# A change to a kernel

A Trainium2 kernel in raw Bass. Each change is traced through the code before it is run; then its result is given, and at the end why.

## The kernel

This version passes the check below. Parts that the changes do not touch are left out, as marked.

~~~python
import itertools
from contextlib import ExitStack
import concourse.bass as bass
import numpy as np
from concourse import mybir
F32 = mybir.dt.float32
F32R = mybir.dt.float32r
BF16 = mybir.dt.bfloat16
ALU = mybir.AluOpType
ACT = mybir.ActivationFunctionType
AX = mybir.AxisListType
P = 128
HI, LO = 0, 1
PASSES = ((HI, HI), (HI, LO), (LO, HI))
D = 512
C = D // P
H = 16
HD = D // H
HG = P // HD
G = H // HG
F = 128
TB = 512
TT = TB // P
KEYS = 154
KREM = KEYS - P
KPAD = 32
E = 8
# ... lines 28 to 31 left out
UNIT = 2 * C * FE + FT * D
# ... lines 33 to 46 left out
def x3_slot(stage, n):
    first = UNIT + n % X3_SLOTS * X3_PART
# ... lines 49 to 55 left out
        self.jobs, self.banks, self.n = jobs, banks, len(jobs)
        self.n_act = sum(a for _, a, _ in jobs)
# ... lines 58 to 66 left out
def constants():
    ident = np.eye(P, dtype=np.float32)
    quad = np.arange(P) // HD
    key = np.arange(P) % HD
    mask = (quad[:, None] == np.arange(HG)).astype(np.float32)
    mask_keys = mask * (key < KREM)[:, None]
    one_col = np.zeros((P, G, HD), np.float32)
    rem_ones = np.zeros((P, G, P), np.float32)
    spread = np.zeros((P, G, P), np.float32)
    for g in range(G):
        one_col[:, g, g] = 1
        for p in range(P):
# ... lines 79 to 96 stand in the diff
    BLK = a["x"].shape[1] // TB
    NBLK = NB * BLK
# ... lines 99 to 101 left out
    q_dram = nc.dram_tensor("q_scratch", [NBLK, 2, HD, H * TB], F32).ap()
    x1_dram = nc.dram_tensor("x1_scratch", [NBLK, P, TT * D], F32).ap()
    xq_dram = nc.dram_tensor("xq_scratch", [NBLK, 2, P, C * TB], F32).ap()
    x3_dram = nc.dram_tensor("x3_scratch", [NBLK, P, C * TB], F32).ap()
    with ExitStack() as whole:
# ... lines 107 to 109 left out
        with ExitStack() as linear:
            kv_w = linear.enter_context(nc.sbuf_tensor("kv_w", [P, NB, H, HD], F32))
            ks_w = linear.enter_context(nc.sbuf_tensor("ks_w", [P, NB, H, HD], F32))
# ... lines 113 to 124 left out
def project(nc, a, NBLK, BLK, x_blk, q_dram, ident, f_w, k3, q_in, kv_w, ks_w, half, stage):
    NB = NBLK // BLK
    STEPS = G * TT
    LAST = NBLK - 1
# ... lines 129 to 133 left out
    def body_jobs(i):
        m, jobs = i + 1, []
# ... lines 136 to 149 left out
    def plan(i):
        units = [(key, n) for key in body_jobs(i) for n in range(length(key))]
        steps = []
        for g in range(G):
            part = units[len(units) * g // G:len(units) * (g + 1) // G]
            pieces = []
            for key, group in itertools.groupby(part, lambda unit: unit[0]):
                ns = [n for _, n in group]
# ... lines 158 to 163 left out
    JOBS = [(0, "T", t) for t in range(TT)]
# ... lines 165 to 168 left out
    ACT_AT, DVE_AT, n_act, n_dve = {}, {}, 0, 0
    for key in JOBS:
        n_act += key[1] in ("T", "Q", "K", "V")
        n_dve += key[1] != "V"
        ACT_AT[key], DVE_AT[key] = n_act, n_dve
    with ExitStack() as ctx:
        def sb(name, shape, dt=F32):
            return ctx.enter_context(nc.sbuf_tensor("pr_" + name, shape, dt))
        def sem(name):
            return ctx.enter_context(nc.semaphore("pr_" + name))
# ... lines 179 to 196 left out
        f_in, next_in, const_in, const_set = sem("f_in"), sem("next_in"), sem("const_in"), sem("const_set")
# ... lines 198 to 210 left out
        with nc.Block() as block:
            @block.sync
            def _(sp):
                def load_x(m):
                    if m:
                        sp.wait_ge(filled, POS[(m - 1, "T", TT - 1)] + 1)
                    sp.dma_start(x[:], x_blk[m]).then_inc(x_in, 16)
# ... lines 218 to 355 left out
                def norm(m, t):
                    dve.wait_ge(rstd_set, m + 1)
                    nc.vector.tensor_scalar(x[:, t], x[:, t], mv[:, t, 0:1], rstd[:, t:t + 1],
                                            ALU.subtract, ALU.mult).then_inc(xn_set, 1)
# ... lines 360 to 530 left out
def attend_linear(nc, a, NBLK, BLK, x_blk, q_dram, x1_dram, xq_dram, ident, f_w, q3, q_in, kv_w, ks_w, half, stage):
    SLOTS, PER, QSLOTS, HBANKS, BANKS = 8, 2, 8, 3, 3
# ... lines 533 to 546 left out
    JOBS = []
# ... lines 548 to 554 left out
    with ExitStack() as ctx:
        def sb(name, shape, dt=F32):
            return ctx.enter_context(nc.sbuf_tensor("li_" + name, shape, dt))
        def sem(name):
            return ctx.enter_context(nc.semaphore("li_" + name))
        wo = sb("wo", [P, 2, C, D], F32R)
        wq = sb("wq", [P, 2, C, D], F32R)
        spread = sb("spread", [P, G, P], F32R)
# ... lines 563 to 579 left out
        bank = [ctx.enter_context(nc.psum_tensor(f"li_bank{n}", [P, 512], F32)) for n in range(BANKS)]
        p_num = ctx.enter_context(nc.psum_tensor("li_p_num", [P, 512], F32))
        p_den = ctx.enter_context(nc.psum_tensor("li_p_den", [P, 512], F32))
        const_in, next_in, spread_set = sem("const_in"), sem("next_in"), sem("spread_set")
# ... lines 584 to 595 left out
        xb_set, stats_set, aggr_set = sem("xb_set"), sem("stats_set"), sem("aggr_set")
# ... lines 597 to 607 left out
        with nc.Block() as block:
            @block.sync
            def _(sp):
                def load_q(b, g):
                    sp.wait_ge(h_full, H * (b - 1) + HG * (g + 1))
                    load_group(sp, q_dram, b, g, q3, q_in[g])
# ... lines 614 to 678 left out
                def take_num(b, g):
                    act.wait_ge(num_full, G * b + g + 1)
                    if b:
                        act.wait_ge(norm_lo, G * (b - 1) + g + 1)
                    nc.scalar.copy(num[:, g], p_num[:]).then_inc(num_taken, 1)
# ... lines 684 to 691 left out
                def reciprocal_high(i, n):
                    cols = slice(n * TB // 2, (n + 1) * TB // 2)
                    act.wait_ge(recip_set, 2 * i + n + 1)
                    nc.scalar.copy(rec[:, HI, cols], den[:, 1, cols]).then_inc(rec_hi, 1)
                def normalised(i, g):
                    if g == 0:
                        act.wait_ge(o_full, TT * i) if i else None
                    act.wait_ge(r_taken, G * i + g + 1)
                    nc.scalar.copy(u_att[:, HI, g], num[:, g]).then_inc(norm_hi, 1)
                def turned(i, t):
                    if t == 0 and i:
                        act.wait_ge(xq_full, G * i)
                    act.wait_ge(t_full, TT * i + t + 1)
                    nc.scalar.copy(u_ln[:, HI, :, t * P:(t + 1) * P],
                                   bank_of(i, "T", t)[:].rearrange("p (c n) -> p c n", c=C)).then_inc(turn_hi, 1)
# ... lines 707 to 770 left out
            def _(dve):
# ... lines 772 to 775 left out
                def normalise(i, g):
                    dve.wait_ge(num_taken, G * i + g + 1)
                    dve.wait_ge(r_full, G * i + g + 1)
                    nc.vector.tensor_tensor(num[:, g], num[:, g], bank_of(i, "R", g)[:], ALU.mult).then_inc(r_taken, 1)
                def add_out(i, t):
# ... lines 781 to 783 left out
                    nc.vector.tensor_tensor(x[:, t], x[:, t], bank_of(i, "O", t)[:], ALU.add).then_inc(o_taken, 1)
# ... lines 785 to 791 left out
                def norm(i, t):
                    n = TT * i + t
                    dve.wait_ge(rstd_set, n + 1)
                    if n >= 2:
                        dve.wait_ge(t_full, n - 1)
                    nc.vector.tensor_scalar(xn[:, t % 2], x[:, t], mv[:, t, 0:1], rstd[:, t:t + 1],
                                            ALU.subtract, ALU.mult).then_inc(xn_set, 1)
                def turned(i, t):
                    part = slice(t * P, (t + 1) * P)
                    dve.wait_ge(turn_hi, TT * i + t + 1)
                    nc.vector.tensor_tensor(u_ln[:, LO, :, part], bank_of(i, "T", t)[:].rearrange("p (c n) -> p c n", c=C),
                                            u_ln[:, HI, :, part].bitcast(F32), ALU.subtract).then_inc(turn_lo, 1)
# ... lines 804 to 816 left out
                def query(m, g):
                    dve.wait_ge(xq_hi, G * m + g + 1)
                    nc.vector.scalar_tensor_tensor(xq[:, g % 2, LO], bank_of(m, "XQ", g)[:], bq[:, g:g + 1],
                                                   xq[:, g % 2, HI].bitcast(F32), ALU.add, ALU.subtract)\
                        .then_inc(xq_taken, 1)
                def slot(i, s, ahead, now, behind):
                    first, second = [(lambda h=h: head(i + 1, h)) if ahead else (lambda: None)
                                     for h in range(PER * s, PER * (s + 1))]
                    if i == -1 and s == SLOTS - 1:
                        dve.wait_ge(const_in, 48)
                        nc.vector.tensor_copy(spread[:], spread_raw).then_inc(spread_set, 1)
                    if s == 1 and now:
                        reciprocal(i, 1)
                    if s == 6 and now:
# ... lines 831 to 855 stand in the diff
                        dve.wait_ge(wo_hi, 1)
# ... lines 857 to 870 left out
            def _(pe):
                def bank_free(key):
                    n = POS[key] - BANKS
                    if n >= 0:
                        m, kind, index = JOBS[n]
# ... lines 876 to 883 left out
                def attend_group(b, g):
                    n = G * b + g
                    pe.wait_ge(qp_set, H * b + HG * (g + 1))
                    slot_of = lambda j: qp[:, (HG * n + j) % QSLOTS]
# ... lines 888 to 899 left out
                def spread_out(i, g):
# ... lines 901 to 904 left out
                        mm = nc.tensor.matmul(bank_of(i, "R", g)[:], spread[:, g], rec[:, s], start=(s == HI),
                                              stop=(s == LO))
# ... lines 907 to 916 left out
                        mm = nc.tensor.matmul(bank_of(i, "O", t)[:], u_att[:, s, g, t * P:(t + 1) * P], wo[:, m, g],
                                              start=(n == 0), stop=(n == MM - 1))
                    if hi == MM:
                        mm.then_inc(o_full, 1)
                def transposes(i, t):
                    bank_free((i, "T", t))
                    pe.wait_ge(xn_set, TT * i + t + 1)
                    for c in range(C):
                        mm = nc.tensor.transpose(bank_of(i, "T", t)[:, c * P:(c + 1) * P], xn[:, t % 2, c * P:(c + 1) * P],
                                                 ident[:])
                    mm.then_inc(t_full, 1)
# ... lines 928 to 940 left out
                def slot(i, s, ahead, now, behind):
                    for h in range(PER * s, PER * (s + 1) if ahead else 0):
                        head(i + 1, h)
                    for job in PLAN[s]:
# ... lines 945 to 947 left out
                        {"XQ": queries, "ND": attend_group, "R": spread_out, "O": out_proj, "T": transposes}[job[0]](
                            m, *job[1:])
                turns(slot)
def attend_cross(nc, a, NB, BLK, x1_dram, xq_dram, x2_dram, x3_dram, ident, half, stage):
    SU = HG + 1
    SLOTS = 2 * SU
    NBLK = NB * BLK
# ... lines 955 to 1006 stand in the diff
        rem_ones = sb("rem_ones", [P, G, P])
        spread = sb("spread", [P, G, P], F32R)
# ... lines 1009 to 1012 left out
        q3 = sb("q3", [ROWS, QRING, HG, TB], F32R)
        u = sb("u", [P, 2, C, TB], F32R)
        xn = sb("xn", [P, 2, D])
        ring = sb("ring", [P, SLOTS, TB])
# ... lines 1017 to 1025 left out
        mxt = sb("mxt", [H, TB], F32R)
        CTXW = P + KPAD + P
        ctx_t = sb("ctx_t", [P, C, CTXW])
        bv = sb("bv", [P, D])
        bank = [ctx.enter_context(nc.psum_tensor(f"cr_bank{n}", [P, 512], F32)) for n in range(BANKS)]
        s_bank = [ctx.enter_context(nc.psum_tensor(f"cr_s_bank{n}", [P, 512], F32)) for n in range(SBANKS)]
# ... lines 1032 to 1039 stand in the diff
        filled, dve_read, act_read, s_full, s_read = (sem("filled"), sem("dve_read"), sem("act_read"), sem("s_full"),
                                                      sem("s_read"))
        heads_used, num_full, num_taken = sem("heads_used"), sem("num_full"), sem("num_taken")
        den_full, den_set, rec_set, recip_set = sem("den_full"), sem("den_set"), sem("rec_set"), sem("recip_set")
        rec_hi = sem("rec_hi")
        norm_hi, norm_lo, mx_in = sem("norm_hi"), sem("norm_lo"), sem("mx_in")
# ... lines 1046 to 1059 stand in the diff
            return (G * i + g) % QRING
        with nc.Block() as block:
            @block.sync
            def _(sp):
                def load_context(b):
                    sp.dma_start(ctx_t[:], a["ctxT"][b].rearrange("(c p) n -> p c n", p=P)).then_inc(ctx_in, 16)
                def load_q(i, g):
                    n = G * i + g
                    if n >= QRING:
                        sp.wait_ge(s_full, SU * (n - QRING + 1))
                    src = xq_dram[i].rearrange("s (j d) (g t) -> s d g j t", j=HG, g=G)
                    for r, s in enumerate((HI, LO, HI)):
# ... lines 1072 to 1089 stand in the diff
                    sp.wait_ge(act_read, ACT_AT[(i, "T", TT - 1)])
                    sp.dma_start(x3_dram[i], x3[:].rearrange("p g t -> p (g t)")).then_inc(x3_out, 16)
                def load_x(i):
                    if i:
                        sp.wait_ge(x2_out, 16 * i)
                        sp.wait_ge(xn_set, TT * i)
                    sp.dma_start(x[:].rearrange("p t d -> p (t d)"), x1_dram[i]).then_inc(x_in, 16)
                load_context(0)
# ... lines 1098 to 1123 stand in the diff
                        sp.dma_start(stage[:, 0:UNIT], a["units"][0]).then_inc(next_in, 16)
                        sp.wait_ge(v_set, 2 * NB)
# ... lines 1126 to 1134 stand in the diff
                sp.wait_ge(next_in, 16 * (1 + X3_SLOTS))
                sp.wait_ge(x2_out, 16 * NBLK)
                sp.wait_ge(x3_out, 16 * NBLK)
# ... lines 1138 to 1148 stand in the diff
                    cols = slice(n * TB // 2, (n + 1) * TB // 2)
# ... lines 1150 to 1152 left out
                def add_bias(i, t):
                    if t == 0:
                        pool.wait_ge(x_in, 16 * (i + 1))
                    nc.gpsimd.tensor_tensor(x[:, t], x[:, t], bias[:], ALU.add).then_inc(xb_set, 1)
                pool.wait_ge(spread_set, 1)
# ... lines 1158 to 1173 left out
            def _(act):
                def context(b, groups=range(G)):
# ... lines 1176 to 1181 left out
                def weights(i, g, lo=0, hi=SU):
# ... lines 1183 to 1188 left out
                    for j in range(lo, hi):
                        act.wait_ge(s_full, SU * n + j + 1)
                        nc.scalar.activation(ring[:, SU * (n % 2) + j], s_bank[(SU * n + j) % SBANKS][:], ACT.Exp,
                                             scale=float(HD) ** -0.5).then_inc(s_read, 1)
                def take_num(i, g):
                    act.wait_ge(num_full, G * i + g + 1)
                    if i:
                        act.wait_ge(norm_lo, G * (i - 1) + g + 1)
                    nc.scalar.copy(num[:, g], p_num[g % 2][:]).then_inc(num_taken, 1)
                def reciprocal_high(i, n):
                    cols = slice(n * TB // 2, (n + 1) * TB // 2)
                    act.wait_ge(recip_set, 2 * i + n + 1)
                    nc.scalar.copy(rec[:, HI, cols], den[:, 1, cols]).then_inc(rec_hi, 1)
                def normalised(i, groups=range(G)):
# ... lines 1203 to 1210 stand in the diff
                        nc.scalar.copy(x3[:, :, t * P:(t + 1) * P],
                                       bank_of(i, "T", t)[:].rearrange("p (c n) -> p c n", c=C)).then_inc(act_read, 1)
                def maxima_out(i):
                    act.wait_ge(filled, POS[(i, "MT")] + 1)
                    if i:
                        act.wait_ge(mx_in, 16 * G * i)
                    nc.scalar.copy(mxt[:], bank_of(i, "MT")[0:H, :]).then_inc(act_read, 1)
                    act.wait_ge(act_read, ACT_AT[(i, "MT")])
# ... lines 1219 to 1224 left out
                for i in range(NBLK):
                    if i == 0:
                        context(0)
# ... lines 1228 to 1259 stand in the diff
                        normalised(i - 1, (2, 3))
                        weights(i, 2, 4, SU)
# ... lines 1262 to 1272 stand in the diff
                normalised(NBLK - 1)
# ... lines 1274 to 1281 stand in the diff
                            .then_inc(dve_read, 1)
                def context_values(b):
                    dve.wait_ge(filled, POS[(b, "CV", 0)] + 1)
                    nc.vector.tensor_tensor(v_w[:, b], bank_of(b, "CV", 0)[:], bv[:], ALU.add).then_inc(dve_read, 1)
                    dve.wait_ge(filled, POS[(b, "CV", 1)] + 1)
                    nc.vector.tensor_tensor(v_tmp, bank_of(b, "CV", 1)[:], bv[:], ALU.add).then_inc(dve_read, 1)
                    dve.wait_ge(dve_read, DVE_AT[(b, "CV", 1)])
                    nc.vector.tensor_tensor(v_rem[:, b, 0:2], v_tmp[:, 0:D // 2].rearrange("p (g j d) -> p g j d", g=2, j=HG),
                                            mask_keys(), ALU.mult).then_inc(v_set, 1)
                    nc.vector.tensor_tensor(v_rem[:, b, 2:4], v_tmp[:, D // 2:D].rearrange("p (g j d) -> p g j d", g=2, j=HG),
                                            mask_keys(), ALU.mult).then_inc(v_set, 1)
                def mask_keys():
                    return small[:, HG:2 * HG].rearrange("p (g j d) -> p g j d", g=1, d=1).broadcast_to([P, 2, HG, HD])
                def maximum(i, g, n):
# ... lines 1296 to 1302 left out
                    src = bank_of(i, "MX", g, n)[:, 0:len(pieces) * KEYS].rearrange("p (n k) -> p n k", k=KEYS)
# ... lines 1304 to 1307 left out
                def maxima(units):
                    for i, _, g, n in units:
                        maximum(i, g, n)
                def divide(i):
# ... lines 1312 to 1314 left out
                    for n in range(2):
                        cols = slice(n * TB // 2, (n + 1) * TB // 2)
                        nc.vector.reciprocal(den[:, 1, cols], den[:, 0, cols]).then_inc(recip_set, 1)
                def normalise(i):
                    for g in range(G):
                        dve.wait_ge(num_taken, G * i + g + 1)
                        dve.wait_ge(filled, POS[(i, "R", g)] + 1)
# ... lines 1322 to 1331 stand in the diff
                    nc.vector.tensor_copy(pause[:], half[:, 0:1])
# ... lines 1333 to 1335 left out
                def norm(i, t):
                    dve.wait_ge(rstd_set, TT * i + t + 1)
                    if t >= 2:
                        dve.wait_ge(filled, POS[(i, "T", t - 2)] + 1)
                    nc.vector.tensor_scalar(xn[:, t % 2], x[:, t], mv[:, t, 0:1], rstd[:, t:t + 1],
                                            ALU.subtract, ALU.mult).then_inc(xn_set, 1)
                dve.wait_ge(w_hi, 1)
                nc.vector.tensor_tensor(wo[:, LO], wo_raw, wo[:, HI].bitcast(F32), ALU.subtract).then_inc(w_lo, 1)
# ... lines 1344 to 1403 stand in the diff
                def bank_free(*key):
                    n = POS[key] - BANKS
                    if n >= 0 and n in ON_ACT:
                        pe.wait_ge(act_read, ACT_AT[JOBS[n]])
                    elif n >= 0:
                        pe.wait_ge(dve_read, DVE_AT[JOBS[n]])
                def context_keys(b, g):
                    if g == 0:
                        pe.wait_ge(ctx_in, 16 * (b + 1))
                    bank_free(b, "CK", g)
                    for c in range(C):
                        mm = nc.tensor.matmul(bank_of(b, "CK", g)[:, 0:KW], wk[:, c, g * P:(g + 1) * P],
                                              ctx_t[:, c, 0:KW], start=(c == 0), stop=(c == C - 1))
                    mm.then_inc(filled, 1)
                def context_values(b, n):
                    bank_free(b, "CV", n)
                    for c in range(C):
                        mm = nc.tensor.matmul(bank_of(b, "CV", n)[:], ctx_t[:, c, n * KW:n * KW + P], wv[:, c],
                                              start=(c == 0), stop=(c == C - 1))
                    mm.then_inc(filled, 1)
                def maximum(i, g, n):
# ... lines 1425 to 1428 left out
                    if g == 0 and n == 0 and i % BLK == 0:
# ... lines 1430 to 1436 stand in the diff
                    for i, _, g, n in units:
                        maximum(i, g, n)
                def turn_maxima(i):
                    bank_free(i, "MT")
                    pe.wait_ge(dve_read, DVE_AT[(i, "MX", G - 1, MU - 1)])
                    for t in range(TT):
                        mm = nc.tensor.transpose(bank_of(i, "MT")[:, t * P:(t + 1) * P], mxp[:, t], ident[:])
                    mm.then_inc(filled, 1)
# ... lines 1445 to 1461 stand in the diff
                    score(i, g, 1)
                    maxima(units[0:2])
                    score(i, g, 2)
                    score(i, g, 3)
                    maxima(units[2:4])
                    score(i, g, 4)
                    maxima(units[4:6])
                def slot(i, g, j):
                    return ring[:, SU * ((G * i + g) % 2) + j]
                def dens_heads(i, g):
                    pe.wait_ge(s_read, SU * (G * i + g) + HG)
# ... lines 1473 to 1496 left out
                def attend(i, g):
# ... lines 1498 to 1503 left out
                def spread_out(i):
# ... lines 1505 to 1507 left out
                            mm = nc.tensor.matmul(bank_of(i, "R", g)[:, cols], spread[:, g], rec[:, s, cols],
                                                  start=(s == HI), stop=(s == LO), skip_group_check=True)
# ... lines 1510 to 1528 left out
                        mm = nc.tensor.matmul(bank_of(i, "O", t)[:], u[:, s, g, t * P:(t + 1) * P], wo[:, m, g],
                                              start=(n == 0), stop=(n == 3 * G - 1))
                    if hi == 3 * G:
                        mm.then_inc(filled, 1)
                def transposes(i, t):
                    bank_free(i, "T", t)
                    pe.wait_ge(xn_set, TT * i + t + 1)
                    for c in range(C):
                        mm = nc.tensor.transpose(bank_of(i, "T", t)[:, c * P:(c + 1) * P],
                                                 xn[:, t % 2, c * P:(c + 1) * P], ident[:])
                    mm.then_inc(filled, 1)
                def out_tile(i, t, units):
                    out_proj(i, t, 0, 6)
                    maxima(units)
# ... lines 1543 to 1571 stand in the diff
                        dens_heads(i - 1, G - 1)
                        score(i, 0, 2)
                        score(i, 0, 3)
# ... lines 1575 to 1619 stand in the diff
                    out_tile(NBLK - 1, t, [])
                for t in range(TT):
                    transposes(NBLK - 1, t)
def experts(nc, a, NB, BLK, x2_dram, x3_dram, out_bat, ident, stage):
    NT = BLK * TT
    WG, WU, WD = 0, C * FE, 2 * C * FE
    with ExitStack() as ctx:
        def sb(name, shape, dt=F32):
            return ctx.enter_context(nc.sbuf_tensor("ex_" + name, shape, dt))
        def sem(name):
            return primed(ctx, nc, sems, "ex_" + name)
# ... lines 1631 to 1645 left out
        lower = sb("lower", [P, E * E])
# ... lines 1647 to 1931 left out
~~~

## The check

Each version is built for the chip and then run in the instruction-level simulator with its race detector on. The run must end, and the outputs must be finite and agree with the reference within bounds. A version can fail by a data race, a semaphore race, a deadlock, NaN or inf, wrong values, a read of memory that it has not written, or a refusal by the build. The simulator fills memory that was never written with NaN and refuses most reads of bytes that still belong to an earlier tile.

## Change 1, to the kernel above

~~~diff
--- before.py
+++ after.py
@@ -79,18 +79,13 @@
             if key[p] < KREM:
                 rem_ones[p, g, 32 * quad[p] + g] = 1
             spread[32 * quad[p] + g, g, p] = 1
-    k_rest = np.zeros((3 * HD + 1, H, P), np.float32)
-    for h in range(H):
-        k_rest[3 * HD, h, HD * (h % HG):HD * (h % HG) + HD] = -1
-    minus_row = np.full((1, H * KEYS), -1, np.float32)
     lower = np.zeros((P, E, E), np.float32)
     for e in range(E):
         lower[:, e, :e] = 1
     small = np.concatenate([mask, mask_keys], 1)
     return {
         "ident": ident, "small": small, "one_col": one_col.reshape(P, -1), "rem_ones": rem_ones.reshape(P, -1),
-        "spread": spread.reshape(P, -1), "k_rest": k_rest.reshape(3 * HD + 1, -1),
-        "minus_row": minus_row, "lower": lower.reshape(P, -1),
+        "spread": spread.reshape(P, -1), "lower": lower.reshape(P, -1),
     }
 def decoder_kernel(nc, a, out):
     NB = a["x"].shape[0]
@@ -831,25 +826,29 @@
                         add_out(i, 3)
                     if i == -1:
                         bend(PER * s + 1)
+                    if s == 2 and behind:
+                        query(i - 1, 1)
+                    if s == 2 and now:
+                        normalise(i, 0)
                     first()
                     if s == 1 and behind:
                         query(i - 1, 0)
-                    if s == 2 and behind:
-                        query(i - 1, 1)
                     if s == 3 and behind:
                         query(i - 1, 2)
-                    if s == 7 and behind:
-                        query(i - 1, 3)
                     if s == 0 and now:
                         reciprocal(i, 0)
                     if s == 2 and now:
-                        for g in range(G):
-                            normalise(i, g)
+                        normalise(i, 1)
+                        normalise(i, 2)
                     if s == 4 and now:
                         add_out(i, 0)
                     if s == 6 and now:
                         norm(i, 2)
+                    if s == 6 and behind:
+                        query(i - 1, 3)
                     second()
+                    if s == 2 and now:
+                        normalise(i, 3)
                     if s == 6 and now:
                         norm(i, 3)
                     if i == -1 and s == 4:
@@ -955,52 +954,39 @@
     QRING = 6
     K3 = 3 * HD
     ROWS = K3 + 1
+    KW = P + KPAD
     PIECES = [[(t, j) for j in range(3)] for t in range(TT)] + [[(t, 3) for t in range(3)], [(3, 3)]]
     MU = len(PIECES)
     mx = lambda i, g: [(i, "MX", g, u) for u in range(MU)]
-    FIRST = lambda i: i % BLK == 0
-    LAST = lambda i: i % BLK == BLK - 1
-    every = lambda i: [key for g in range(G) for key in mx(i, g)]
-    ahead = lambda i, g: [] if LAST(i) else mx(i + 1, g)
-    def turn_jobs(i):
-        o, t = (lambda n: [(i - 1, "O", n)]), [(i - 1, "T", n) for n in range(TT)]
-        spread_jobs = [(i - 1, "R", g) for g in range(G)]
-        keys, values = (lambda b: [(b, "CK", g) for g in range(G)]), (lambda b: [(b, "CV", n) for n in range(2)])
-        jobs = []
-        if i == 0:
-            jobs += keys(0) + values(0) + every(0) + [(0, "MT")]
-        elif FIRST(i):
-            e = every(i)
-            jobs += e[0:4] + spread_jobs
-            for n in range(TT):
-                jobs += e[4 + 5 * n:6 + 5 * n] + o(n) + e[6 + 5 * n:9 + 5 * n]
-            jobs += [(i, "MT")] + t
-        fetch = LAST(i) and i + 1 < NBLK
+    ahead = lambda i, g: mx(i + 1, g) if i + 1 < NBLK else []
+    FETCH = lambda i: i % BLK == BLK - 2 and i + BLK < NBLK
+    def turn_jobs(i, first, second):
+        one = lambda kind, *ns: [(i - 1, kind, n) for n in ns] if i else []
+        keys = lambda b, *ns: [(b, "CK", g) for g in ns]
+        values = lambda b: [(b, "CV", n) for n in range(2)]
+        b = i // BLK + 1
+        jobs = keys(0, *range(G)) + values(0) + [key for g in range(G) for key in mx(0, g)] + [(0, "MT")] if i == 0 else []
         m = ahead(i, 2)
-        jobs += ahead(i, 0) + (keys(i // BLK + 1) if fetch else [])
-        if FIRST(i):
-            return jobs + ahead(i, 1) + m + ahead(i, 3) + [(i + 1, "MT")]
-        jobs += spread_jobs + ahead(i, 1) + (values(i // BLK + 1) if fetch else [])
-        jobs += m[0:2] + o(0) + m[2:5] + o(1) + m[5:6] + ahead(i, 3) + o(2) + o(3)
-        return jobs + ([] if LAST(i) else [(i + 1, "MT")]) + t
-    JOBS = [key for i in range(NBLK) for key in turn_jobs(i)]
-    JOBS += [(NBLK - 1, "R", g) for g in range(G)] + [(NBLK - 1, "O", t) for t in range(TT)]
-    JOBS += [(NBLK - 1, "T", t) for t in range(TT)]
+        jobs += ahead(i, 0) + one("R", *range(G)) + ahead(i, 1)
+        jobs += m[0:first] + one("O", 0) + m[first:second] + one("O", 1) + m[second:] + ahead(i, 3) + one("O", 2)
+        jobs += [(i + 1, "MT")] if i + 1 < NBLK else []
+        jobs += (keys(b, 0, 1) if FETCH(i) else []) + one("O", 3) + (keys(b, 2, 3) if FETCH(i) else [])
+        return jobs + one("T", 0, 1) + (values(b) if FETCH(i) else []) + one("T", 2, 3)
+    LAST_JOBS = [(NBLK - 1, kind, n) for kind in ("R", "O", "T") for n in range(G)]
+    JOBS = [key for i in range(NBLK) for key in turn_jobs(i, 2, 5)] + LAST_JOBS
+    VECTOR_JOBS = [key for i in range(NBLK) for key in turn_jobs(i, 3, MU) if key[1] not in ("T", "MT")] + LAST_JOBS[:-TT]
     POS = {key: n for n, key in enumerate(JOBS)}
     BANKS, SBANKS = 3, 2
     ON_ACT = [n for n, key in enumerate(JOBS) if key[1] in ("T", "MT")]
-    DVE_AT, ACT_AT, n_act = {}, {}, 0
-    for n, key in enumerate(JOBS):
-        n_act += n in ON_ACT
-        DVE_AT[key], ACT_AT[key] = n + 1 - n_act, n_act
+    DVE_AT = {key: n + 1 for n, key in enumerate(VECTOR_JOBS)}
+    ACT_AT = {JOBS[n]: at + 1 for at, n in enumerate(ON_ACT)}
     with ExitStack() as ctx:
         def sb(name, shape, dt=F32):
             return ctx.enter_context(nc.sbuf_tensor("cr_" + name, shape, dt))
         def sem(name):
             return ctx.enter_context(nc.semaphore("cr_" + name))
         wo = sb("wo", [P, 2, C, D], F32R)
-        k_main = sb("k_main", [ROWS, H, KEYS], F32R)
-        k_rest = sb("k_rest", [ROWS, H, P], F32R)
+        k_w = sb("k_w", [ROWS, NB, H, KW], F32R)
         v_w = sb("v_w", [P, NB, D])
         v_rem = sb("v_rem", [P, NB, G, HG, HD])
         one_col = sb("one_col", [P, G, HD])
@@ -1032,8 +1018,8 @@
         p_num = [ctx.enter_context(nc.psum_tensor(f"cr_p_num{n}", [P, 512], F32)) for n in range(2)]
         p_den = ctx.enter_context(nc.psum_tensor("cr_p_den", [P, 512], F32))
         w_hi, w_lo, const_in, late_in, zero_set = sem("w_hi"), sem("w_lo"), sem("const_in"), sem("late_in"), sem("zero_set")
-        next_in, ctx_in, raw_in = sem("next_in"), sem("ctx_in"), sem("raw_in")
-        k_init, spread_set = sem("k_init"), sem("spread_set")
+        next_in, ctx_in = sem("next_in"), sem("ctx_in")
+        k_zero, k_row, spread_set = sem("k_zero"), sem("k_row"), sem("spread_set")
         k_hi, v_set, k_in = sem("k_hi"), sem("v_set"), sem("k_in")
         x_in, x2_out, x3_out = sem("x_in"), sem("x2_out"), sem("x3_out")
         q_in = [sem(f"q_in{n}") for n in range(QRING)]
@@ -1046,14 +1032,11 @@
         xb_set, stats_set, aggr_set, var_set = sem("xb_set"), sem("stats_set"), sem("aggr_set"), sem("var_set")
         rstd_set, xn_set = sem("rstd_set"), sem("xn_set")
         wk, wv, wo_raw = [staged(stage, n) for n in range(3)]
-        KW = P + KPAD
         late = stage[:, 2 * C * D:3 * C * D]
         k_nat = late[:, 0:2 * G * KW].bitcast(F32R).rearrange("p (s g k) -> p s g k", s=2, g=G)
         v_tmp = late[:, 2 * G * KW:2 * G * KW + D]
-        flat = ring[:].rearrange("p n t -> p (n t)")
-        rest_raw, row_raw = flat[0:ROWS, 0:H * P], flat[K3:ROWS, H * P:H * P + H * KEYS]
         spread_raw = xn[:, 0].rearrange("p (g n) -> p g n", g=G)
-        K_DMAS = 2 * 3 * HG
+        K_DMAS = 3 * HG
         def bank_of(*key):
             return bank[POS[key] % BANKS]
         def slot_of(i, g):
@@ -1072,18 +1055,12 @@
                         sp.dma_start(q3[r * HD:(r + 1) * HD, n % QRING].bitcast(F32), src[s, :, g]).then_inc(q_in[n % QRING], 16)
                 def place_keys(b):
                     sp.wait_ge(dve_read, DVE_AT[(b, "CK", G - 1)])
-                    if b:
-                        sp.wait_ge(s_full, G * SU * BLK * b)
-                    else:
-                        sp.wait_ge(k_init, 2)
+                    if b == 0:
+                        sp.wait_ge(k_zero, NB)
                     for r, s in enumerate((HI, HI, LO)):
-                        rows = slice(r * HD, (r + 1) * HD)
                         for j in range(HG):
-                            src = k_nat[j * HD:(j + 1) * HD, s].bitcast(F32)
-                            sp.dma_start(k_main[rows].rearrange("p (g j) k -> p g j k", j=HG)[:, :, j].bitcast(F32),
-                                         src[:, :, 0:KEYS]).then_inc(k_in, 16)
-                            sp.dma_start(k_rest[rows].rearrange("p (g j) k -> p g j k", j=HG)[:, :, j, j * HD:(j + 1) * HD]
-                                         .bitcast(F32), src[:, :, P:KW]).then_inc(k_in, 16)
+                            sp.dma_start(k_w[r * HD:(r + 1) * HD, b].rearrange("p (g j) k -> p g j k", j=HG)[:, :, j, 0:KEYS]
+                                         .bitcast(F32), k_nat[j * HD:(j + 1) * HD, s, :, 0:KEYS].bitcast(F32)).then_inc(k_in, 16)
                 def stores(i):
                     sp.wait_ge(dve_read, DVE_AT[(i, "O", TT - 1)])
                     sp.dma_start(x2_dram[i], x[:].rearrange("p t d -> p (t d)")).then_inc(x2_out, 16)
@@ -1098,26 +1075,25 @@
                 sp.dma_start(bk[:], a["bkT"]).then_inc(const_in, 16)
                 sp.dma_start(small[:], a["small"]).then_inc(const_in, 16)
                 sp.dma_start(bv[:], a["bv"].broadcast_to([P, D])).then_inc(const_in, 16)
-                sp.dma_start(rest_raw, a["k_rest"]).then_inc(raw_in, 16)
-                sp.dma_start(row_raw, a["minus_row"]).then_inc(raw_in, 16)
-                for g in range(G):
-                    load_q(0, g)
+                load_q(0, 0)
+                load_q(0, 1)
+                place_keys(0)
+                load_q(0, 2)
+                load_q(0, 3)
                 for dst, src in ((one_col[:], "one_col"), (rem_ones[:], "rem_ones"), (spread_raw, "spread")):
                     sp.dma_start(dst.rearrange("p g n -> p (g n)"), a[src]).then_inc(late_in, 16)
                 sp.dma_start(bias[:], a["bo"].broadcast_to([P, D])).then_inc(late_in, 16)
-                place_keys(0)
                 load_q(1, 0)
                 load_q(1, 1)
                 load_x(0)
                 for i in range(NBLK):
-                    if FIRST(i) and i:
-                        stores(i - 1)
-                        load_x(i)
                     for n in (4 * i + 6, 4 * i + 7, 4 * i + 8, 4 * i + 9):
                         if n < G * NBLK:
                             load_q(n // G, n % G)
-                    if i % BLK == 1 and i + BLK < NBLK:
+                    if i % BLK == 0 and i + BLK < NBLK:
                         load_context(i // BLK + 1)
+                    if FETCH(i):
+                        place_keys(i // BLK + 1)
                     if i == NBLK - 2:
                         sp.wait_ge(dve_read, DVE_AT[(NB - 1, "CV", 1)])
                         sp.wait_ge(k_in, 16 * K_DMAS * NB)
@@ -1126,9 +1102,7 @@
                         sp.wait_ge(x3_out, 16 * 2)
                         for n in range(X3_SLOTS):
                             sp.dma_start(x3_slot(stage, n), x3_part(x3_dram, n)).then_inc(next_in, 16)
-                    if LAST(i) and i + 1 < NBLK:
-                        place_keys(i // BLK + 1)
-                    if not FIRST(i):
+                    if i:
                         stores(i - 1)
                         load_x(i)
                 stores(NBLK - 1)
@@ -1138,11 +1112,11 @@
             @block.gpsimd
             def _(pool):
                 nc.gpsimd.memset(mxp[:], 0.0).then_inc(zero_set, 1)
-                pool.wait_ge(raw_in, 32)
-                nc.gpsimd.tensor_copy(k_rest[:].rearrange("p h k -> p (h k)"), rest_raw).then_inc(k_init, 1)
-                pool.wait_ge(k_init, 1)
-                nc.gpsimd.tensor_copy(k_main[K3:ROWS].rearrange("p h k -> p (h k)"), row_raw).then_inc(k_init, 1)
-                pool.wait_ge(k_init, 2)
+                for b in range(NB):
+                    nc.gpsimd.memset(k_w[:, b].bitcast(F32), 0.0).then_inc(k_zero, 1)
+                pool.wait_ge(k_zero, NB)
+                nc.gpsimd.memset(k_w[K3:ROWS, :, :, 0:KEYS].bitcast(F32), -1.0).then_inc(k_row, 1)
+                pool.wait_ge(k_row, 1)
                 pool.wait_ge(late_in, 64)
                 nc.gpsimd.tensor_copy(spread[:], spread_raw).then_inc(spread_set, 1)
                 def reciprocal_low(i, n):
@@ -1203,8 +1177,8 @@
                     for g in groups:
                         act.wait_ge(dve_read, DVE_AT[(i, "R", g)])
                         nc.scalar.copy(u[:, HI, g], num[:, g]).then_inc(norm_hi, 1)
-                def turned(i):
-                    for t in range(TT):
+                def turned(i, tiles=range(TT)):
+                    for t in tiles:
                         if t == 0 and i:
                             act.wait_ge(x3_out, 16 * i)
                         act.wait_ge(filled, POS[(i, "T", t)] + 1)
@@ -1228,32 +1202,15 @@
                         maxima_out(0)
                         weights(0, 0)
                         weights(0, 1)
-                    elif FIRST(i):
-                        take_num(i - 1, G - 1)
-                        reciprocal_high(i - 1, 0)
-                        reciprocal_high(i - 1, 1)
-                        normalised(i - 1)
-                        maxima_out(i)
-                        turned(i - 1)
-                        weights(i, 0)
-                        weights(i, 1)
+                        take_num(0, 0)
+                        weights(0, 2)
                     else:
                         weights(i, 0)
                         reciprocal_high(i - 1, 0)
                         take_num(i - 1, G - 1)
                         weights(i, 1, 0, 2)
                         reciprocal_high(i - 1, 1)
-                        fetch = LAST(i) and i + 1 < NBLK
-                        if fetch:
-                            context(i // BLK + 1, (0, 1))
-                        weights(i, 1, 2, 4)
-                        if fetch:
-                            context(i // BLK + 1, (2, 3))
-                        weights(i, 1, 4, SU)
-                    if FIRST(i):
-                        take_num(i, 0)
-                        weights(i, 2)
-                    else:
+                        weights(i, 1, 2, SU)
                         weights(i, 2, 0, 2)
                         normalised(i - 1, (0, 1))
                         weights(i, 2, 2, 4)
@@ -1262,11 +1219,15 @@
                         take_num(i, 0)
                     take_num(i, 1)
                     weights(i, 3)
-                    if not LAST(i):
+                    if i + 1 < NBLK:
                         maxima_out(i + 1)
+                    if FETCH(i):
+                        context(i // BLK + 1)
+                    if i:
+                        turned(i - 1, (0, 1))
                     take_num(i, 2)
-                    if not FIRST(i):
-                        turned(i - 1)
+                    if i:
+                        turned(i - 1, (2, 3))
                 take_num(NBLK - 1, G - 1)
                 reciprocal_high(NBLK - 1, 0)
                 reciprocal_high(NBLK - 1, 1)
@@ -1274,8 +1235,8 @@
                 turned(NBLK - 1)
             @block.vector
             def _(dve):
-                def context_keys(b):
-                    for g in range(G):
+                def context_keys(b, groups=range(G)):
+                    for g in groups:
                         dve.wait_ge(k_hi, G * b + g + 1)
                         nc.vector.scalar_tensor_tensor(k_nat[:, LO, g], bank_of(b, "CK", g)[:, 0:KW], bk[:, g:g + 1],
                                                        k_nat[:, HI, g].bitcast(F32), ALU.add, ALU.subtract)\
@@ -1322,10 +1283,11 @@
                         nc.vector.tensor_tensor(num[:, g], num[:, g], bank_of(i, "R", g)[:], ALU.mult)\
                             .then_inc(dve_read, 1)
                 def add_out(i, t):
-                    n = TT * i + t
-                    dve.wait_ge(xb_set, n + 1)
+                    dve.wait_ge(xb_set, TT * i + t + 1)
                     dve.wait_ge(filled, POS[(i, "O", t)] + 1)
                     nc.vector.tensor_tensor(x[:, t], x[:, t], bank_of(i, "O", t)[:], ALU.add).then_inc(dve_read, 1)
+                def moments(i, t):
+                    n = TT * i + t
                     dve.wait_ge(dve_read, DVE_AT[(i, "O", t)])
                     nc.vector.bn_stats(stats[:, t], x[:, t]).then_inc(stats_set, 1)
                     dve.wait_ge(stats_set, n + 1)
@@ -1344,60 +1306,51 @@
                 dve.wait_ge(const_in, 48)
                 dve.wait_ge(w_lo, 1)
                 for i in range(NBLK):
-                    m = ahead(i, 2)
+                    m, m3 = ahead(i, 2), ahead(i, 3)
                     if i == 0:
                         context_keys(0)
                         context_values(0)
-                        maxima(every(0))
-                        maxima(ahead(0, 0))
-                    elif FIRST(i):
-                        e = every(i)
-                        divide(i - 1)
-                        maxima(e[0:4])
-                        normalise(i - 1)
-                        for t in range(TT):
-                            maxima(e[4 + 5 * t:6 + 5 * t])
-                            add_out(i - 1, t)
-                            maxima(e[6 + 5 * t:9 + 5 * t])
-                            if t in (1, 2):
-                                norm(i - 1, t - 1)
-                        norm(i - 1, 2)
-                        norm(i - 1, 3)
-                        maxima(ahead(i, 0))
-                    else:
-                        divide(i - 1)
-                        maxima(ahead(i, 0))
-                        if LAST(i) and i + 1 < NBLK:
-                            context_keys(i // BLK + 1)
-                        normalise(i - 1)
+                        for g in range(G):
+                            maxima(mx(0, g))
+                        for g in range(G):
+                            maxima(ahead(0, g))
+                        continue
+                    divide(i - 1)
+                    maxima(ahead(i, 0))
+                    normalise(i - 1)
                     maxima(ahead(i, 1))
-                    if FIRST(i):
-                        maxima(m)
-                        maxima(ahead(i, 3))
-                        continue
-                    if LAST(i) and i + 1 < NBLK:
-                        context_values(i // BLK + 1)
-                    maxima(m[0:2])
+                    maxima(m[0:3])
                     add_out(i - 1, 0)
-                    maxima(m[2:5])
+                    maxima(m[3:5])
+                    moments(i - 1, 0)
+                    maxima(m[5:6])
+                    add_out(i - 1, 1)
+                    maxima(m3[0:2])
+                    moments(i - 1, 1)
+                    maxima(m3[2:4])
                     norm(i - 1, 0)
-                    add_out(i - 1, 1)
-                    maxima(m[5:6])
-                    maxima(ahead(i, 3))
+                    maxima(m3[4:6])
                     norm(i - 1, 1)
                     add_out(i - 1, 2)
+                    moments(i - 1, 2)
+                    if FETCH(i):
+                        context_keys(i // BLK + 1, (0, 1))
                     add_out(i - 1, 3)
+                    moments(i - 1, 3)
+                    if FETCH(i):
+                        context_keys(i // BLK + 1, (2, 3))
                     norm(i - 1, 2)
                     norm(i - 1, 3)
+                    if FETCH(i):
+                        context_values(i // BLK + 1)
                 divide(NBLK - 1)
                 normalise(NBLK - 1)
                 add_out(NBLK - 1, 0)
-                add_out(NBLK - 1, 1)
-                norm(NBLK - 1, 0)
-                add_out(NBLK - 1, 2)
-                norm(NBLK - 1, 1)
-                add_out(NBLK - 1, 3)
-                norm(NBLK - 1, 2)
+                moments(NBLK - 1, 0)
+                for t in range(1, TT):
+                    add_out(NBLK - 1, t)
+                    moments(NBLK - 1, t)
+                    norm(NBLK - 1, t - 1)
                 norm(NBLK - 1, 3)
             @block.tensor
             def _(pe):
@@ -1430,7 +1383,8 @@
                         pe.wait_ge(k_in, 16 * K_DMAS * (i // BLK + 1))
                     for at, (t, j) in enumerate(PIECES[n]):
                         mm = nc.tensor.matmul(bank_of(i, "MX", g, n)[:, at * KEYS:(at + 1) * KEYS],
-                                              q3[0:K3, slot_of(i, g), j, t * P:(t + 1) * P], k_main[0:K3, g * HG + j],
+                                              q3[0:K3, slot_of(i, g), j, t * P:(t + 1) * P],
+                                              k_w[0:K3, i // BLK, g * HG + j, 0:KEYS],
                                               start=True, stop=True, skip_group_check=True)
                     mm.then_inc(filled, 1)
                 def maxima(units):
@@ -1445,17 +1399,20 @@
                 def score(i, g, j):
                     n = SU * (G * i + g)
                     if g == 0 and j == 0:
+                        if i == 0:
+                            pe.wait_ge(k_row, 1)
                         pe.wait_ge(mx_in, 16 * G * (i + 1))
                     if n + j >= SBANKS:
                         pe.wait_ge(s_read, n + j - SBANKS + 1)
                     out = s_bank[(n + j) % SBANKS][:]
                     if j < HG:
-                        mm = nc.tensor.matmul(out, k_main[:, g * HG + j, 0:P], q3[:, slot_of(i, g), j], start=True,
+                        mm = nc.tensor.matmul(out, k_w[:, i // BLK, g * HG + j, 0:P], q3[:, slot_of(i, g), j], start=True,
                                               stop=True)
                     else:
                         for h in range(HG):
-                            mm = nc.tensor.matmul(out, k_rest[:, g * HG + h], q3[:, slot_of(i, g), h], start=(h == 0),
-                                                  stop=(h == HG - 1))
+                            mm = nc.tensor.matmul(out[h * HD:(h + 1) * HD], k_w[:, i // BLK, g * HG + h, P:KW].bitcast(F32),
+                                                  q3[:, slot_of(i, g), h].bitcast(F32), start=True, stop=True,
+                                                  skip_group_check=True)
                     mm.then_inc(s_full, 1)
                 def scores(i, g, units):
                     score(i, g, 0)
@@ -1543,29 +1500,18 @@
                     out_proj(i, t, 6, 3 * G)
                 pe.wait_ge(w_lo, 1)
                 for i in range(NBLK):
-                    m, b = ahead(i, 2), i // BLK
+                    m, b = ahead(i, 2), i // BLK + 1
                     if i == 0:
                         for g in range(G):
                             context_keys(0, g)
                         for n in range(2):
                             context_values(0, n)
-                        maxima(every(0))
+                        for g in range(G):
+                            maxima(mx(0, g))
                         turn_maxima(0)
                         pe.wait_ge(late_in, 64)
                         pe.wait_ge(spread_set, 1)
                         scores(0, 0, [])
-                    elif FIRST(i):
-                        e = every(i)
-                        attend(i - 1, G - 1)
-                        maxima(e[0:4])
-                        spread_out(i - 1)
-                        for t in range(TT):
-                            out_tile(i - 1, t, e[4 + 5 * t:6 + 5 * t])
-                            maxima(e[6 + 5 * t:9 + 5 * t])
-                        turn_maxima(i)
-                        for t in range(TT):
-                            transposes(i - 1, t)
-                        scores(i, 0, [])
                     else:
                         score(i, 0, 0)
                         score(i, 0, 1)
@@ -1575,45 +1521,44 @@
                         dens_rest(i - 1, G - 1)
                         score(i, 0, 4)
                         nums(i - 1, G - 1)
-                    if LAST(i) and i + 1 < NBLK:
-                        score(i, 1, 0)
-                        score(i, 1, 1)
-                        context_keys(b + 1, 0)
-                        context_keys(b + 1, 1)
-                        score(i, 1, 2)
-                        score(i, 1, 3)
-                        context_keys(b + 1, 2)
-                        context_keys(b + 1, 3)
-                        score(i, 1, 4)
-                    else:
-                        scores(i, 1, ahead(i, 0))
-                    if FIRST(i):
-                        pe.wait_ge(v_set, 2 * (b + 1))
+                    scores(i, 1, ahead(i, 0))
+                    if i % BLK == 0:
+                        pe.wait_ge(v_set, 2 * b)
                     attend(i, 0)
-                    if not FIRST(i):
+                    if i:
                         spread_out(i - 1)
                     scores(i, 2, ahead(i, 1))
-                    if LAST(i) and i + 1 < NBLK:
-                        context_values(b + 1, 0)
-                        context_values(b + 1, 1)
                     attend(i, 1)
-                    if FIRST(i):
-                        maxima(m)
-                    else:
+                    if i:
                         out_tile(i - 1, 0, m[0:2])
                         maxima(m[2:3])
                         out_tile(i - 1, 1, m[3:5])
                         maxima(m[5:6])
+                    else:
+                        maxima(m)
                     scores(i, 3, ahead(i, 3))
-                    if not FIRST(i):
+                    if i:
                         out_tile(i - 1, 2, [])
+                    if i + 1 < NBLK:
+                        turn_maxima(i + 1)
+                    if FETCH(i):
+                        context_keys(b, 0)
+                        context_keys(b, 1)
+                    if i:
                         out_tile(i - 1, 3, [])
-                    if not LAST(i):
-                        turn_maxima(i + 1)
+                    if FETCH(i):
+                        context_keys(b, 2)
+                        context_keys(b, 3)
+                    if i:
+                        transposes(i - 1, 0)
+                        transposes(i - 1, 1)
                     attend(i, 2)
-                    if not FIRST(i):
-                        for t in range(TT):
-                            transposes(i - 1, t)
+                    if FETCH(i):
+                        context_values(b, 0)
+                        context_values(b, 1)
+                    if i:
+                        transposes(i - 1, 2)
+                        transposes(i - 1, 3)
                 attend(NBLK - 1, G - 1)
                 spread_out(NBLK - 1)
                 for t in range(TT):
~~~

### Trace

1. Hunks in order.
   - Constants: `k_rest` and `minus_row` go.
   - Linear `slot`: `query(i-1,1)`, `query(i-1,3)` and the `normalise` calls move.
   - Cross jobs: one `turn_jobs(i, first, second)`. `DVE_AT` now comes from `VECTOR_JOBS`, `ACT_AT` from `ON_ACT`.
   - Tensors: `k_w [97, NB, 16, 160]` F32R replaces `k_main` and `k_rest`. `k_zero` and `k_row` replace `k_init` and `raw_in`. `K_DMAS` becomes 12.
   - SP: `place_keys`, `load_context` and `stores` move.
   - Pool: memsets of `k_w`.
   - ACT: `turned` is split, `context` moves.
   - DVE: `moments` is split from `add_out`, and the order changes.
   - PE: the remainder score becomes four 32-row fp32 matmuls, and the order changes.

2. Initialisation of `k_w`. Pool runs NB memsets of 0.0 (`k_zero` to NB), waits for NB, then sets `k_w[K3:ROWS, :, :, 0:KEYS]` to -1.0 (`k_row`).
   - Could a key DMA land before a zero? `place_keys(0)` holds `sp.wait_ge(k_zero, NB)`, and SP issues b=1 later, so no.
   - The DMAs write rows 0..95; the -1 row is partition 96. These are disjoint.
   - Scores read row 96: `pe.wait_ge(k_row, 1)` at i=0, which serves every later block on the PE queue.
   - Columns 154..159 are read only through `P:KW` and hold the zeros, ordered through `k_in`. Every byte read has a writer.

3. Key DMA shapes and counts. The destination `[:, :, j, 0:KEYS]` of a 32-row slice is [32,4,154]; the source `k_nat[j*32:.., s, :, 0:KEYS]` is [32,4,154]. 3×4 = 12 DMAs match `K_DMAS`, so PE waits for 192, then 384. Can b=1 increments meet the b=0 wait? `place_keys(1)` waits for DVE's CK of b=1, which follows PE's CK fill, which follows PE's wait for 192. Closed.

4. Remainder score. `out[h*HD:(h+1)*HD]` with `k_w[..., P:KW].bitcast(F32)` has M=32, K=97, N=512: one 2 KiB bank, start partitions 0/32/64/96. The Trainium skill's PSUM page says `first_mm` clears bits per bank and quadrant, so four `start=True` groups in four quadrants do not disturb each other, and all 128 partitions that Exp reads are written.
   - Do padded keys spoil the values? Their column, row 96 included, is zero, so the score is 0 and Exp gives 1. `mask_keys` and `rem_ones` use `key < KREM` and drop them. Finite and correct.

5. JOBS against PE. For i ≥ 1 the list is ahead0, R0..3, ahead1, m0 m1 O0 m2 m3 m4 O1 m5, ahead3, O2, MT, CK0 CK1 O3 CK2 CK3 T0 T1 CV0 CV1 T2 T3. PE issues `out_tile(0, m[0:2])`, m2, `out_tile(1, m[3:5])`, m5, scores 3, O2, `turn_maxima`, CK0/1, O3, CK2/3, T0/1, `attend(i, 2)`, CV0/1, T2/3. The `filled` increments come in that same order.

6. `VECTOR_JOBS` against DVE: m[0:3], O0, m[3:6], O1, ahead3, O2, CK0/1, O3, CK2/3, CV. The DVE code runs `m[0:3]`, `add_out 0`, `m[3:5]`, `m[5:6]`, `add_out 1`, and so on, which agrees. `moments` and `norm` do not increment `dve_read`. For i=0 the prefix is CK, CV, mx(0,g), then ahead(0,0..3), also equal. `LAST_JOBS[:-TT]` drops exactly the four T jobs. ACT order MT(i+1), T0, T1, T2, T3 equals `ON_ACT`.

7. Can the order difference deadlock three banks? Put O0 at p: m2 p+1, m3 p+2, m4 p+3, O1 p+4, m5 p+5. m4 needs O0 read; DVE reads O0 after m2, which needs only m0 freed. O1 needs m2, m5 needs m3. The next maxima need m4, then O1, which is read after m5. It drains.

8. The fetch turn. With O2 at q: CK1 needs O2; O3 needs MT (ACT); CK2 needs CK0; CK3 needs CK1; T0 needs O3; T1 needs CK2; CV0 needs CK3; CV1 needs T0; T2 needs T1; T3 needs CV0. ACT runs `maxima_out`, `context`, `turned (0,1)`, `take_num(i,2)`, `turned (2,3)`. DVE runs `norm 2` (waits T0), `norm 3` (waits T1), then CV. T3 waits for CV0, which DVE reads after norm 3, and norm 3 needs only T1. No cycle.

9. If BLK were 2, FETCH(0) would hold while DVE's `continue` at i=0 skips the CK work, and PE and ACT would wait. The value of BLK is in inputs not printed. The new split of load at `i % BLK == 0` and fetch at BLK-2 is consistent with BLK ≥ 3, where i=0 never fetches. This stays an open risk.

10. Context reload with no wait of its own. `load_context(1)` at i=0 overwrites `ctx_t`. Ahead of it on SP, `load_q` for n=6..9 waits `s_full` 5, 10, 15, 20. PE raises these after its context matmuls, and matmuls complete in program order by the skill's TensorE page. Later batches follow the same waits.

11. SP progress. `place_keys` in turn i precedes `stores(i-1)`. DVE's turn i needs x of i-1, loaded in SP trip i-1; `turned(i-1)` waits `x3_out` 16*(i-1), stored in trip i-1. No cycle. At NBLK-2 the last fetch has already been issued.

12. `xn` reuse. `norm(i-1,0)` has no wait of its own on the transposes, but DVE has already waited `filled` for ahead(i,0) or O0, positions after T3 of block i-2. The `moments` call waits `DVE_AT[(i,"O",t)]` before bn_stats. Closed.

13. Linear reorder. `normalise(i,0)` now precedes head 4 of i+1. PE's heads 4 and 5 before R0 would need heads 1 and 2 drained from three head banks, done in slots 0 and 1. `query(i-1,3)` at slot 6 depends on `PLAN`, whose lines are left out. Even from PE slot 7, heads 14 and 15 need heads 11 and 12, both done on DVE before this query. No cycle is shown.

14. Space: per partition `k_w` takes NB*10240 bytes against 18048 removed. At NB=2 that adds 2432. The total cannot be formed.

15. Weighing: no certain fault is found. The riskiest new access is the scores' read of the pad columns and row 96 of `k_w`, closed by `sp.wait_ge(k_zero, NB)` and `pe.wait_ge(k_row, 1)`. What remains is the unseen BLK, the plan and the space. The forecast is a pass.

Verdict before the run: it passes the check (chance of passing: 77 in 100).

### Result

The version passed the check. It also gave the right result on a Trainium2 chip.

## Why change 1 passed

A near version failed with a data race:

~~~text
PsumBankConflict: PSUM bank conflict (core 0): PE WRITE(cr_bank0) and the earlier DVE READ(cr_bank0) both use PSUM bank 0, partitions 0-31, and nothing orders them: the earlier instruction is DVE instruction #883 and engine PE is only synchronized with DVE instructions through #882.
Prior Instruction I-10969 : DVE TensorTensor wait:S[cr_filled]>=79 out=[dt.float32@cr_x_set+512:[[2048, 128], [1, 512]]] in=[dt.float32@cr_x_set+512:[[2048, 128], [1, 512]], dt.float32@cr_bank0_set:[[512, 128], [1, 512]]] op=AluOpType.add  update:S[cr_dve_read]++1
[cut]
~~~

From that version to this one:

~~~diff
--- before.py
+++ after.py
@@ -961,5 +961,5 @@
     ahead = lambda i, g: mx(i + 1, g) if i + 1 < NBLK else []
     FETCH = lambda i: i % BLK == BLK - 2 and i + BLK < NBLK
-    def turn_jobs(i):
+    def turn_jobs(i, first, second):
         one = lambda kind, *ns: [(i - 1, kind, n) for n in ns] if i else []
         keys = lambda b, *ns: [(b, "CK", g) for g in ns]
@@ -969,18 +969,16 @@
         m = ahead(i, 2)
         jobs += ahead(i, 0) + one("R", *range(G)) + ahead(i, 1)
-        jobs += m[0:2] + one("O", 0) + m[2:5] + one("O", 1) + m[5:6] + ahead(i, 3) + one("O", 2)
+        jobs += m[0:first] + one("O", 0) + m[first:second] + one("O", 1) + m[second:] + ahead(i, 3) + one("O", 2)
         jobs += [(i + 1, "MT")] if i + 1 < NBLK else []
         jobs += (keys(b, 0, 1) if FETCH(i) else []) + one("O", 3) + (keys(b, 2, 3) if FETCH(i) else [])
         return jobs + one("T", 0, 1) + (values(b) if FETCH(i) else []) + one("T", 2, 3)
-    JOBS = [key for i in range(NBLK) for key in turn_jobs(i)]
-    JOBS += [(NBLK - 1, "R", g) for g in range(G)] + [(NBLK - 1, "O", t) for t in range(TT)]
-    JOBS += [(NBLK - 1, "T", t) for t in range(TT)]
+    LAST_JOBS = [(NBLK - 1, kind, n) for kind in ("R", "O", "T") for n in range(G)]
+    JOBS = [key for i in range(NBLK) for key in turn_jobs(i, 2, 5)] + LAST_JOBS
+    VECTOR_JOBS = [key for i in range(NBLK) for key in turn_jobs(i, 3, MU) if key[1] not in ("T", "MT")] + LAST_JOBS[:-TT]
     POS = {key: n for n, key in enumerate(JOBS)}
     BANKS, SBANKS = 3, 2
     ON_ACT = [n for n, key in enumerate(JOBS) if key[1] in ("T", "MT")]
-    DVE_AT, ACT_AT, n_act = {}, {}, 0
-    for n, key in enumerate(JOBS):
-        n_act += n in ON_ACT
-        DVE_AT[key], ACT_AT[key] = n + 1 - n_act, n_act
+    DVE_AT = {key: n + 1 for n, key in enumerate(VECTOR_JOBS)}
+    ACT_AT = {JOBS[n]: at + 1 for at, n in enumerate(ON_ACT)}
     with ExitStack() as ctx:
         def sb(name, shape, dt=F32):
~~~

The easiest place to break is the meaning of `DVE_AT`. PE fills `m2 m3 m4 O1 m5`. DVE runs `maxima(m[0:3])`, `add_out(i - 1, 0)`, `maxima(m[3:5])`, `maxima(m[5:6])`, `add_out(i - 1, 1)`, so it reads m2 before O0 and m5 before O1. A `dve_read` target must count reads in DVE's own order. `DVE_AT = {key: n + 1 for n, key in enumerate(VECTOR_JOBS)}`, with `turn_jobs(i, 3, MU)`, gives that order; `POS` keeps PE's order for the banks.

The near version used `n + 1 - n_act` over `JOBS`. Its message fits: `cr_filled >= 79` and `cr_x_set+512` are block 0's O1. Recount: 31 jobs to the first MT, 24 maxima, MT, then 6 + 4 + 6 + 2, O0, 3, O1 gives 79; position 78 is bank 0. The old `DVE_AT` of O1 is 79 - 2 = 77, but DVE's 77th read is m5 and O1's is the 78th. The PE writer is likely the second maximum of group 3, position 81. PE is thus ordered through #882 only, and add #883 is open. The new map gives 78. The rule is from the code; the PSUM page confirms the bank hazard.

The trace in hindsight. The forecast was right. Step 6 decided it: it ran DVE's order "m[0:3], O0, m[3:6], O1" against `VECTOR_JOBS`, which is what makes each `dve_read` target true. Step 15 named the `k_w` pad read as riskiest, though the near version broke at the map of step 6. Step 9's doubt on BLK is settled by the message: with `FETCH(0)` true, six more context jobs would precede O1 and its wait would be 85, not 79. Step 13 rested on the left-out `PLAN`, and step 14 on an unformed total; the pass settles both for this build and run.

To carry over. When one engine consumes shared banks in another order than the producer fills them, recount each counter target in the consumer's own order, job by job, and keep the bank index in the producer's order.
